# Lead distances of the B-row broadcast pipeline (TensorE spread, ScalarE copy, GpSimd product) in the selective scan

A Trainium2 kernel in raw Bass, reviewed for correctness before it was run.

## The reference

~~~python
import numpy as np
import jax
import jax.numpy as jnp
def _softmax(x, axis=-1):
    return jax.nn.softmax(x, axis=axis)
def _gelu(x):
    return jax.nn.gelu(x, approximate=True)
def _silu(x):
    return jax.nn.silu(x)
def _sigmoid(x):
    return jax.nn.sigmoid(x)
def _layernorm(x, axis=-1, eps=1e-05):
    m = jnp.mean(x, axis=axis, keepdims=True)
    v = jnp.var(x, axis=axis, keepdims=True)
    return (x - m) / jnp.sqrt(v + eps)
def _scatter_add(tgt, idx, src, axis=0):
    return tgt.at[idx].add(src)
def _segment_sum(src, seg, n):
    return jax.ops.segment_sum(src, seg, n)
kernel_name = 'mk_recurrent_d1_jaxref_r8_dfaeb2'
def setup_inputs(seed: int=0):
    np.random.seed(seed)
    _w = jnp.asarray
    def _L0_attn_setup():
        import jax, jax.numpy as jnp
        import numpy as np
        from jax import lax
        D_MODEL, D_STATE, D_CONV, EXPAND = (128, 16, 4, 2)
        D_INNER = D_MODEL * EXPAND
        BATCH, SEQ = (4, 256)
        def _mamba_forward(x, W_in, conv_w, conv_b, W_x, W_dt, b_dt, A_log, D, W_out):
            batch, seq_len, _ = x.shape
            xz = x @ W_in
            x_in, z = jnp.split(xz, 2, axis=-1)
            x_c = lax.conv_general_dilated(x_in.transpose(0, 2, 1), conv_w, window_strides=(1,), padding=[(D_CONV - 1, 0)], feature_group_count=D_INNER, dimension_numbers=('NCH', 'OIH', 'NCH')) + conv_b[None, :, None]
            x_conv = jax.nn.silu(x_c.transpose(0, 2, 1))
            A = -jnp.exp(A_log)
            Bm, Cm = jnp.split(x_conv @ W_x, 2, axis=-1)
            dt = jax.nn.softplus(x_conv @ W_dt + b_dt)
            def step(h, ins):
                u_t, dt_t, B_t, C_t = ins
                dA = jnp.exp(dt_t[:, :, None] * A)
                h = dA * h + (dt_t * u_t)[:, :, None] * B_t[:, None, :]
                y_t = jnp.einsum('bdn,bn->bd', h, C_t)
                return (h, y_t)
            h0 = jnp.zeros((batch, D_INNER, D_STATE), dtype=x.dtype)
            xs = (x_conv.transpose(1, 0, 2), dt.transpose(1, 0, 2), Bm.transpose(1, 0, 2), Cm.transpose(1, 0, 2))
            _, ys = lax.scan(step, h0, xs)
            y = ys.transpose(1, 0, 2)
            y = y + x_conv * D
            y = y * jax.nn.silu(z)
            return y @ W_out
        key = jax.random.key(seed)
        ks = jax.random.split(key, 9)
        s = lambda fan_in: 1.0 / np.sqrt(fan_in)
        return {'x': jax.random.normal(ks[0], (BATCH, SEQ, D_MODEL), dtype=jnp.float32), 'W_in': jax.random.normal(ks[1], (D_MODEL, 2 * D_INNER), dtype=jnp.float32) * s(D_MODEL), 'conv_w': jax.random.normal(ks[2], (D_INNER, 1, D_CONV), dtype=jnp.float32) * s(D_CONV), 'conv_b': jax.random.normal(ks[3], (D_INNER,), dtype=jnp.float32) * 0.01, 'W_x': jax.random.normal(ks[4], (D_INNER, 2 * D_STATE), dtype=jnp.float32) * s(D_INNER), 'W_dt': jax.random.normal(ks[5], (D_INNER, D_INNER), dtype=jnp.float32) * s(D_INNER), 'b_dt': jax.random.normal(ks[6], (D_INNER,), dtype=jnp.float32) * 0.01, 'A_log': jnp.log(jnp.arange(1, D_STATE + 1, dtype=jnp.float32)), 'D': jnp.ones((D_INNER,), dtype=jnp.float32), 'W_out': jax.random.normal(ks[7], (D_INNER, D_MODEL), dtype=jnp.float32) * s(D_INNER)}
    _L0_attn_in = _L0_attn_setup()
    def _L0_ffn_setup():
        import jax, jax.numpy as jnp
        import numpy as np
        B, S, N_EMBD = (4, 512, 128)
        HIDDEN = 4 * N_EMBD
        M_BITS_FC = 3
        M_BITS_PROJ = 3
        BLOCK_K = 32
        def block_quant(v, m_bits, bk):
            *lead, K = v.shape
            vb = v.reshape(*lead, K // bk, bk)
            amax = jnp.max(jnp.abs(vb), axis=-1, keepdims=True)
            tiny = jnp.asarray(2.0 ** (-126), v.dtype)
            e = jnp.floor(jnp.log2(jnp.maximum(amax, tiny)))
            scale = jnp.exp2(e - m_bits)
            q = jnp.round(vb / scale) * scale
            q = vb + jax.lax.stop_gradient(q - vb)
            return q.reshape(v.shape)
        def lowprec_linear(x, w, b, m_bits, bk):
            xq = block_quant(x, m_bits, bk)
            wq = block_quant(w, m_bits, bk)
            return jnp.einsum('bsk,nk->bsn', xq, wq) + b
        key = jax.random.key(seed)
        k0, k1, k2 = jax.random.split(key, 3)
        x = jax.random.normal(k0, (B, S, N_EMBD), jnp.float32)
        w_fc = jax.random.normal(k1, (HIDDEN, N_EMBD), jnp.float32) * (1.0 / np.sqrt(N_EMBD))
        b_fc = jnp.zeros((HIDDEN,), jnp.float32)
        w_proj = jax.random.normal(k2, (N_EMBD, HIDDEN), jnp.float32) * (1.0 / np.sqrt(HIDDEN))
        b_proj = jnp.zeros((N_EMBD,), jnp.float32)
        return {'x': x, 'w_fc': w_fc, 'b_fc': b_fc, 'w_proj': w_proj, 'b_proj': b_proj}
    _L0_ffn_in = _L0_ffn_setup()
    _d = {'L0_attn_x': _L0_attn_in['x'], 'L0_attn_W_in': _L0_attn_in['W_in'], 'L0_attn_conv_w': _L0_attn_in['conv_w'], 'L0_attn_conv_b': _L0_attn_in['conv_b'], 'L0_attn_W_x': _L0_attn_in['W_x'], 'L0_attn_W_dt': _L0_attn_in['W_dt'], 'L0_attn_b_dt': _L0_attn_in['b_dt'], 'L0_attn_A_log': _L0_attn_in['A_log'], 'L0_attn_D': _L0_attn_in['D'], 'L0_attn_W_out': _L0_attn_in['W_out'], 'L0_ffn_w_fc': _L0_ffn_in['w_fc'], 'L0_ffn_b_fc': _L0_ffn_in['b_fc'], 'L0_ffn_w_proj': _L0_ffn_in['w_proj'], 'L0_ffn_b_proj': _L0_ffn_in['b_proj']}
    _x0 = _d['L0_attn_x']
    _d['L0_attn_x'] = jax.random.normal(jax.random.fold_in(jax.random.key(seed), 1), (4, 512, 128), dtype=_x0.dtype)
    del _x0
    return _d
def reference(L0_attn_x, L0_attn_W_in, L0_attn_conv_w, L0_attn_conv_b, L0_attn_W_x, L0_attn_W_dt, L0_attn_b_dt, L0_attn_A_log, L0_attn_D, L0_attn_W_out, L0_ffn_w_fc, L0_ffn_b_fc, L0_ffn_w_proj, L0_ffn_b_proj):
    def _L0_attn_ref(x, W_in, conv_w, conv_b, W_x, W_dt, b_dt, A_log, D, W_out):
        import jax, jax.numpy as jnp
        import numpy as np
        from jax import lax
        D_MODEL, D_STATE, D_CONV, EXPAND = (128, 16, 4, 2)
        D_INNER = D_MODEL * EXPAND
        BATCH, SEQ = (4, 256)
        def _mamba_forward(x, W_in, conv_w, conv_b, W_x, W_dt, b_dt, A_log, D, W_out):
            batch, seq_len, _ = x.shape
            xz = x @ W_in
            x_in, z = jnp.split(xz, 2, axis=-1)
            x_c = lax.conv_general_dilated(x_in.transpose(0, 2, 1), conv_w, window_strides=(1,), padding=[(D_CONV - 1, 0)], feature_group_count=D_INNER, dimension_numbers=('NCH', 'OIH', 'NCH')) + conv_b[None, :, None]
            x_conv = jax.nn.silu(x_c.transpose(0, 2, 1))
            A = -jnp.exp(A_log)
            Bm, Cm = jnp.split(x_conv @ W_x, 2, axis=-1)
            dt = jax.nn.softplus(x_conv @ W_dt + b_dt)
            def step(h, ins):
                u_t, dt_t, B_t, C_t = ins
                dA = jnp.exp(dt_t[:, :, None] * A)
                h = dA * h + (dt_t * u_t)[:, :, None] * B_t[:, None, :]
                y_t = jnp.einsum('bdn,bn->bd', h, C_t)
                return (h, y_t)
            h0 = jnp.zeros((batch, D_INNER, D_STATE), dtype=x.dtype)
            xs = (x_conv.transpose(1, 0, 2), dt.transpose(1, 0, 2), Bm.transpose(1, 0, 2), Cm.transpose(1, 0, 2))
            _, ys = lax.scan(step, h0, xs)
            y = ys.transpose(1, 0, 2)
            y = y + x_conv * D
            y = y * jax.nn.silu(z)
            return y @ W_out
        return _mamba_forward(x, W_in, conv_w, conv_b, W_x, W_dt, b_dt, A_log, D, W_out)
    def _L0_ffn_ref(x, w_fc, b_fc, w_proj, b_proj):
        import jax, jax.numpy as jnp
        import numpy as np
        B, S, N_EMBD = (4, 512, 128)
        HIDDEN = 4 * N_EMBD
        M_BITS_FC = 3
        M_BITS_PROJ = 3
        BLOCK_K = 32
        def block_quant(v, m_bits, bk):
            *lead, K = v.shape
            vb = v.reshape(*lead, K // bk, bk)
            amax = jnp.max(jnp.abs(vb), axis=-1, keepdims=True)
            tiny = jnp.asarray(2.0 ** (-126), v.dtype)
            e = jnp.floor(jnp.log2(jnp.maximum(amax, tiny)))
            scale = jnp.exp2(e - m_bits)
            q = jnp.round(vb / scale) * scale
            q = vb + jax.lax.stop_gradient(q - vb)
            return q.reshape(v.shape)
        def lowprec_linear(x, w, b, m_bits, bk):
            xq = block_quant(x, m_bits, bk)
            wq = block_quant(w, m_bits, bk)
            return jnp.einsum('bsk,nk->bsn', xq, wq) + b
        h = lowprec_linear(x, w_fc, b_fc, M_BITS_FC, BLOCK_K)
        h = jax.nn.gelu(h, approximate=False)
        return lowprec_linear(h, w_proj, b_proj, M_BITS_PROJ, BLOCK_K)
    x = L0_attn_x
    xn = _layernorm(x, axis=-1)
    s = _L0_attn_ref(xn, L0_attn_W_in, L0_attn_conv_w, L0_attn_conv_b, L0_attn_W_x, L0_attn_W_dt, L0_attn_b_dt, L0_attn_A_log, L0_attn_D, L0_attn_W_out)
    g = _silu(_L0_ffn_ref(xn, L0_ffn_w_fc, L0_ffn_b_fc, L0_ffn_w_proj, L0_ffn_b_proj))
    x = x + s * g
    return x
_drawn_inputs = setup_inputs
def setup_inputs(seed=0):
    import zlib
    import numpy as np
    out = dict(_drawn_inputs(seed))
    spreads = {'L0_attn_D': (1.0, 0.569), 'L0_ffn_b_fc': (0.0, 0.1), 'L0_ffn_b_proj': (0.0, 0.1)}
    factors = {'L0_attn_conv_b': 8.0, 'L0_attn_b_dt': 40.79}
    for name, (base, spread) in spreads.items():
        noise = np.random.default_rng([zlib.crc32(name.encode()), seed]).standard_normal(out[name].shape)
        drawn = base * np.exp(spread * noise) if base else spread * noise
        out[name] = jnp.asarray(drawn.astype(out[name].dtype))
    for name, factor in factors.items():
        out[name] = (out[name] * factor).astype(out[name].dtype)
    return out
~~~

## The kernel before

This version passed the check below.

~~~python
import concourse.bass as bass
from concourse import mybir
from contextlib import ExitStack
def mamba_gated_ffn_kernel(
    nc: bass.Bass,
    x: bass.AP,
    W_in: bass.AP,
    conv_w: bass.AP,
    conv_b: bass.AP,
    W_x: bass.AP,
    W_dt: bass.AP,
    b_dt: bass.AP,
    A_log: bass.AP,
    D: bass.AP,
    W_out: bass.AP,
    w_fc: bass.AP,
    b_fc: bass.AP,
    w_proj: bass.AP,
    b_proj: bass.AP,
    out: bass.AP,
):
    f32 = mybir.dt.float32
    i32 = mybir.dt.int32
    bf16 = mybir.dt.bfloat16
    ALU = mybir.AluOpType
    ACT = mybir.ActivationFunctionType
    AXX = mybir.AxisListType.X
    P = 128
    B, S, DM = x.shape
    DI = W_dt.shape[0]
    NH = DI // P
    NS = A_log.shape[0]
    TAPS = conv_w.shape[2]
    PAD = TAPS - 1
    HID = w_fc.shape[0]
    KC = HID // P
    TB = S // P
    NB = B * TB
    QB = 32
    M_BITS = 3
    MAGIC = 1.5 * 2.0 ** (23 - M_BITS)
    EXP_MASK = 0x7F800000
    SIGN_OFF = 0x7FFFFFFF
    TINY = 2.0 ** -126
    EPS = 1e-5
    SPLIT = 3
    R = 2 * NS
    x_v = x.rearrange("b (k p) m -> b p k m", p=P)
    out_v = out.rearrange("b (k p) m -> b p k m", p=P)
    ctx = ExitStack()
    with ctx:
        def sb(name, shape, dt=f32):
            return ctx.enter_context(nc.sbuf_tensor(name, shape, dt))
        def sem(name):
            return ctx.enter_context(nc.semaphore(name))
        win = sb("win", [P, 2 * DI])
        wk = sb("wk", [P, TAPS, DI])
        taps = sb("taps", [P, NH, TAPS])
        cb = sb("cb", [P, NH])
        wx3 = sb("wx3", [P, NH, SPLIT, R])
        wdt = sb("wdt", [P, NH, DI])
        bdt = sb("bdt", [P, NH])
        alog = sb("alog", [P, NS])
        aexp = sb("aexp", [P, NS])
        aneg = sb("aneg", [P, NS])
        dskip = sb("dskip", [P, NH])
        diagd = sb("diagd", [P, NH, P])
        wout = sb("wout", [P, NH, DM])
        wfc = sb("wfc", [P, KC, DM])
        wpj = sb("wpj", [P, HID])
        wam = sb("wam", [P, 2 * HID // QB])
        wmg = sb("wmg", [P, 2 * HID // QB])
        wq = sb("wq", [P, 2, HID], bf16)
        wqT = sb("wqT", [P, 2, HID], bf16)
        bias = sb("bias", [SPLIT, HID + DM])
        bhi = sb("bhi", [SPLIT, 2, HID + DM], bf16)
        bres = sb("bres", [SPLIT, 2, HID + DM])
        later = sb("later", [SPLIT, 2])
        bsp = sb("bsp", [SPLIT, HID + DM], bf16)
        ones3 = sb("ones3", [SPLIT, P], bf16)
        ident = sb("ident", [P, P])
        identb = sb("identb", [P, P], bf16)
        sel = sb("sel", [SPLIT * R, R, P], bf16)
        xt = sb("xt", [P, NB, DM])
        xn = sb("xn", [P, NB, DM])
        stat = sb("stat", [P, NB, 6])
        mv = sb("mv", [P, NB, 2])
        std = sb("std", [P, NB])
        rstd = sb("rstd", [P, NB])
        eps = sb("eps", [P, 2])
        xam = sb("xam", [P, NB * DM // QB])
        xmg = sb("xmg", [P, NB * DM // QB])
        xqs = sb("xqs", [P, 2, NB, DM], bf16)
        xq, xqT = xqs[:, 0, :, :], xqs[:, 1, :, :]
        xnT = sb("xnT", [P, B * (PAD + S)])
        xnTb = xnT[:, :].rearrange("p (b s) -> p b s", b=B)
        xc = sb("xc", [P, NH, B, S])
        sz = sb("sz", [P, NH, B, S])
        dts = sb("dts", [P, NH, B, S])
        spv = sb("spv", [P, NH, B, S])
        dtu = spv
        bct = sb("bct", [2 * R, S])
        parts = sb("parts", [SPLIT * R, B, S], bf16)
        hf = sb("hf", [P, 2, TB, HID])
        ham = sb("ham", [P, 2, TB * HID // QB])
        hmg = sb("hmg", [P, 2, TB * HID // QB])
        hq = sb("hq", [P, 2, TB, HID], bf16)
        hqT = sb("hqT", [P, TB, KC, P], bf16)
        g = xn
        cw = hq[:, 0, :, :].rearrange("p a c -> p (a c)").bitcast(f32)
        wtmp = hqT[:, :, :, :].rearrange("p a c t -> p (a c t)").bitcast(f32)
        RB, RH, RC = 4, 2, 4
        bsb = sb("bsb", [P, RB, S])
        dbu = sb("dbu", [P, RB, NH * S])
        hb = xnT[:, 0:RH * NH * S].rearrange("p (r s) -> p r s", r=RH)
        hc = hf[:, :, :, :].rearrange("p a t m -> p (a t m)").rearrange("p (r s) -> p r s", r=RC)
        xin = dbu[:, :, :].rearrange("p r s -> p (r s)")[:, 0:(B - 1) * NH * (PAD + S)].rearrange(
            "p (b h s) -> p b h s", b=B - 1, h=NH)
        yg = sb("yg", [P, NH, S])
        ps = ctx.enter_context(nc.psum_tensor("ps", [P, 8, S], f32))
        ld_x = [sem(f"ld_x{b}") for b in range(B)]
        ld_in = sem("ld_in")
        ld_w = sem("ld_w")
        s_id = sem("s_id")
        s_ident = sem("s_ident")
        s_sel = sem("s_sel")
        s_wk = sem("s_wk")
        s_wm = sem("s_wm")
        s_hm = sem("s_hm")
        s_dtu = sem("s_dtu")
        s_dbu = sem("s_dbu")
        s_v = sem("s_v")
        s_var = sem("s_var")
        s_xn = sem("s_xn")
        s_xmg = sem("s_xmg")
        s_xq = sem("s_xq")
        s_wmg = sem("s_wmg")
        s_wq = sem("s_wq")
        s_bsp = sem("s_bsp")
        s_aneg = sem("s_aneg")
        s_diag = sem("s_diag")
        s_pad = sem("s_pad")
        s_conv = sem("s_conv")
        s_parts = sem("s_parts")
        s_abs = sem("s_abs")
        s_dt = sem("s_dt")
        s_hmg = sem("s_hmg")
        s_hq = sem("s_hq")
        s_scan = sem("s_scan")
        s_hc = sem("s_hc")
        s_yfree = sem("s_yfree")
        s_og = sem("s_og")
        s_res = sem("s_res")
        s_std = sem("s_std")
        s_tev = sem("s_tev")
        s_u = sem("s_u")
        s_mev = sem("s_mev")
        s_vev = sem("s_vev")
        s_hi = sem("s_hi")
        s_gev = sem("s_gev")
        s_g = sem("s_g")
        s_aexp = sem("s_aexp")
        s_spe = sem("s_spe")
        s_ln = sem("s_ln")
        s_bsb = sem("s_bsb")
        s_da = sem("s_da")
        s_tps = sem("s_tps")
        s_mps = sem("s_mps")
        s_vps = sem("s_vps")
        s_bcps = sem("s_bcps")
        s_gps = sem("s_gps")
        s_bps = sem("s_bps")
        s_cps = sem("s_cps")
        s_sum = sem("s_sum")
        s_ops = sem("s_ops")
        s_out = sem("s_out")
        T_BANK, M_BANK, BC_BANK, V_BANK, G_BANK = (0, 1), (2, 3, 4), (5, 1, 5, 4), (6, 7), 0
        DA_BANK, BB_BANK, CB_BANK, Y_BANK, O_BANK = 0, 3, (4, 5), 6, 2
        CREDIT_SCAN, CREDIT_B, CREDIT_SUM = NH * RB, RB, NH * RC
        CREDIT_DA = CREDIT_SCAN - NH + 1
        LEAD, LEAD_COPY = 4, 2
        GATE_AT, PROJ_AT, FINAL_AT = 1, 3, 9
        SKIP_AT = 9
        SILU_AT, STEPS_AT = 15, 13
        BACK_AT = 0
        BACK_LAG = 4
        T_W, T_XQ = B, B + 2
        M_STEPS = ["in0", "in1", "in2", "in3", "fc0", "fc1", "fc2", "fc3"]
        V_STEPS = ["dt0", "dt1", "dt2", "hq0", "dt3", "hq1", "hq2", "hq3"]
        BACK = 2
        BACK_STEPS = [(b, j) for b in range(BACK, B) for j in range(NH + 1)]
        M_SLOTS, V_SLOTS = 2 * NH, NH
        assert M_SLOTS == TB and V_SLOTS == TB * KC // 8
        def in_part(b, i):
            return (i + NH) % M_SLOTS if b == 0 else i
        def m_slot(step, j):
            return M_SLOTS * M_STEPS.index(step) + j
        def v_slot(step, j):
            return V_SLOTS * V_STEPS.index(step) + j
        def conv_done(b, k, j):
            return ((b - 1) * TAPS + k) * NH + j + 1
        def back_step(n):
            k, off = divmod(n - BACK_AT, 2)
            return BACK_STEPS[k] if off == 0 and 0 <= k < len(BACK_STEPS) else None
        def tbank(i):
            return ps[:, T_BANK[i % 2], :]
        def mbank(i):
            return ps[:, M_BANK[i % 3], :]
        def vbank(i):
            return ps[:, V_BANK[i % 2], :]
        def flat(ap):
            return ap.rearrange("p a c -> p (a c)")
        def blocks(ap):
            return ap.rearrange("p (a c) -> p a c", c=QB)
        def spread(ap):
            return ap.unsqueeze(2).broadcast_to([ap.shape[0], ap.shape[1], QB])
        block = ctx.enter_context(nc.Block())
        IN_LOADS = [
            (win[:, :], W_in),
            (cw, conv_w.rearrange("d o k -> o (d k)").broadcast_to([P, DI * TAPS])),
            (cb[:, :], conv_b.rearrange("(h p) -> p h", p=P)),
            (taps[:, :, :], conv_w.rearrange("(h p) o k -> p h (o k)", p=P)),
        ]
        W_LOADS = [
            (wfc[:, :, :], w_fc.rearrange("(c p) k -> p c k", p=P)),
            (wpj[:, :], w_proj),
            (bias[:, 0:HID], b_fc.unsqueeze(0).broadcast_to([SPLIT, HID])),
            (bias[:, HID:HID + DM], b_proj.unsqueeze(0).broadcast_to([SPLIT, DM])),
            (wdt[:, :, :], W_dt.rearrange("(h p) n -> p h n", p=P)),
            (bdt[:, :], b_dt.rearrange("(h p) -> p h", p=P)),
            (alog[:, :], A_log.unsqueeze(0).broadcast_to([P, NS])),
            (dskip[:, :], D.rearrange("(h p) -> p h", p=P)),
            (wout[:, :, :], W_out.rearrange("(h p) n -> p h n", p=P)),
        ] + [(wx3[:, :, k, :], W_x.rearrange("(h p) n -> p h n", p=P)) for k in range(SPLIT)]
        IN_LOADED, LOADED = 16 * len(IN_LOADS), 16 * len(W_LOADS)
        @block.sync
        def _(sp):
            with nc.allow_non_contiguous_dma(reason="per-channel vectors, one element per partition"):
                sp.dma_start(xt[:, 0:TB, :], x_v[0]).then_inc(ld_x[0], 16)
                for dst, src in IN_LOADS:
                    sp.dma_start(dst, src).then_inc(ld_in, 16)
                for b in range(1, B):
                    sp.dma_start(xt[:, b * TB:(b + 1) * TB, :], x_v[b]).then_inc(ld_x[b], 16)
                for dst, src in W_LOADS:
                    sp.dma_start(dst, src).then_inc(ld_w, 16)
            for b in range(B):
                sp.wait_ge(s_res, b + 1)
                sp.dma_start(out_v[b], xt[:, b * TB:(b + 1) * TB, :]).then_inc(s_out, 16)
            sp.wait_ge(s_out, 16 * B)
        @block.gpsimd
        def _(pool):
            pool.memset(ident[:, :], 0.0).then_inc(s_id, 1)
            pool.memset(ones3[:, :], 1.0).then_inc(s_id, 1)
            pool.wait_ge(s_id, 1)
            pool.affine_select(out=ident[:, :], in_=ident[:, :], compare_op=ALU.not_equal, fill=1.0, base=0,
                               pattern=[[-1, P]], channel_multiplier=1).then_inc(s_ident, 1)
            pool.wait_ge(s_ident, 1)
            pool.tensor_copy(identb[:, :], ident[:, :]).then_inc(s_ident, 1)
            pool.wait_ge(ld_in, IN_LOADED)
            pool.tensor_tensor(wk[:, :, :], win[:, 0:DI].unsqueeze(1).broadcast_to([P, TAPS, DI]),
                               cw.rearrange("p (d k) -> p k d", k=TAPS), ALU.mult).then_inc(s_wk, 1)
            pool.wait_ge(s_wmg, 1)
            pool.tensor_tensor(blocks(wtmp[:, 0:HID]), blocks(flat(wfc[:, :, :])), spread(wmg[:, 0:HID // QB]),
                               ALU.add).then_inc(s_wm, 1)
            pool.tensor_tensor(blocks(wtmp[:, HID:2 * HID]), blocks(wpj[:, :]), spread(wmg[:, HID // QB:]),
                               ALU.add).then_inc(s_wm, 1)
            pool.memset(sel[:, :, :], 0.0).then_inc(s_id, 1)
            pool.wait_ge(s_id, 3)
            for k in range(SPLIT):
                pool.affine_select(out=sel[:, :, :], in_=sel[:, :, :], compare_op=ALU.not_equal, fill=1.0,
                                   base=-R * k, pattern=[[-1, R], [0, P]], channel_multiplier=1).then_inc(s_sel, 1)
                pool.wait_ge(s_sel, k + 1)
            for b in range(B):
                pool.wait_ge(s_hmg, b + 1)
                pool.tensor_tensor(blocks(flat(hf[:, b % 2, :, :])), blocks(flat(hf[:, b % 2, :, :])), spread(hmg[:, b % 2, :]),
                                   ALU.add).then_inc(s_hm, 1)
                if b == 0:
                    pool.wait_ge(s_wk, 1)
                if b >= 2:
                    pool.wait_ge(s_vps, v_slot(f"hq{b - 2}", V_SLOTS - 1) + 1)
                pool.wait_ge(s_hm, b + 1)
                pool.tensor_tensor(blocks(flat(hq[:, b % 2, :, :])), blocks(flat(hf[:, b % 2, :, :])),
                                   spread(hmg[:, b % 2, :]), ALU.subtract).then_inc(s_hq, 1)
            def dbu_unit(b, n, unit, ready):
                pool.wait_ge(s_dtu, ready)
                pool.wait_ge(s_bsb, unit)
                pool.tensor_tensor(dbu[:, n % RB, :].rearrange("p (h s) -> p h s", h=NH), dtu[:, :, b, :],
                                   bsb[:, n % RB, :].unsqueeze(1).broadcast_to([P, NH, S]),
                                   ALU.mult).then_inc(s_dbu, 1)
            for n in range(NS):
                dbu_unit(0, n, n + 1, 1)
            with pool.Fori(1, B) as b:
                for n in range(NS):
                    dbu_unit(b, n, pool.snap(pool.to_reg(b * NS + (n + 1))), B)
        @block.scalar
        def _(act):
            act.wait_ge(s_pad, 2)
            act.activation(eps[:, 1:2], eps[:, 0:1], ACT.Sqrt).then_inc(s_std, 1)
            def deviation(b):
                act.wait_ge(s_var, b + 1)
                act.activation(std[:, b * TB:(b + 1) * TB], mv[:, b * TB:(b + 1) * TB, 1], ACT.Sqrt,
                               bias=eps[:, 0:1]).then_inc(s_std, 1)
            def t_out(i, dst, src):
                act.wait_ge(s_tps, i + 1)
                act.activation(dst, src, ACT.Copy).then_inc(s_tev, 1)
            def x_out(b):
                t_out(b, xnTb[:, b, PAD:PAD + S], tbank(b))
            def silus(b):
                for at in range(2 * NH):
                    i, j = m_slot(f"in{b}", at), in_part(b, at)
                    act.wait_ge(s_mps, i + 1)
                    if j < NH and b >= 1:
                        act.activation(xin[:, b - 1, j, PAD:PAD + S], mbank(i), ACT.Copy).then_inc(s_mev, 1)
                    elif j < NH:
                        act.activation(xc[:, j, b, :], mbank(i), ACT.Silu, bias=cb[:, j:j + 1]).then_inc(s_mev, 1)
                    else:
                        act.activation(sz[:, j - NH, b, :], mbank(i), ACT.Silu).then_inc(s_mev, 1)
            def conv_silu(b):
                for j in range(NH):
                    act.wait_ge(s_conv, conv_done(b, TAPS - 1, j))
                    act.activation(xc[:, j, b, :], xc[:, j, b, :], ACT.Silu, bias=cb[:, j:j + 1]).then_inc(s_u, 1)
            def gelus(b):
                if b >= 2:
                    act.wait_ge(s_hq, b - 1)
                for j in range(TB):
                    i = m_slot(f"fc{b}", j)
                    act.wait_ge(s_mps, i + 1)
                    act.activation(hf[:, b % 2, j, :], mbank(i), ACT.Gelu).then_inc(s_mev, 1)
            def hq_out(b, j):
                i = v_slot(f"hq{b}", j)
                src = vbank(i) if b < BACK else ps[:, O_BANK, :]
                act.wait_ge(s_vps, i + 1)
                act.activation(hqT[:, 2 * j:2 * j + 2, :, :],
                               src.bitcast(bf16).rearrange("p (a c t) -> p a c t", a=2, c=KC),
                               ACT.Copy).then_inc(s_vev, 1)
            def g_out(b):
                act.wait_ge(s_gps, b + 1)
                act.activation(g[:, b * TB:(b + 1) * TB, :],
                               ps[:, G_BANK if b < BACK else O_BANK, :].rearrange("p (a c) -> p a c", c=DM),
                               ACT.Copy).then_inc(s_gev, 1)
            def bc_out(b):
                act.wait_ge(s_bcps, b + 1)
                act.activation(parts[:, b, :], ps[0:SPLIT * R, BC_BANK[b], :], ACT.Copy).then_inc(s_hi, 1)
            def dt_out(b):
                for j in range(NH):
                    i = v_slot(f"dt{b}", j)
                    act.wait_ge(s_vps, i + 1)
                    act.activation(spv[:, j, b, :], vbank(i), ACT.Identity, bias=bdt[:, j:j + 1]).then_inc(s_vev, 1)
            def sp_exp(b):
                act.wait_ge(s_abs, b + 1)
                act.activation(dts[:, :, b, :], dts[:, :, b, :], ACT.Exp, scale=-1.0).then_inc(s_spe, 1)
            def sp_ln(b):
                act.wait_ge(s_spe, b + 1)
                act.activation(dts[:, :, b, :], dts[:, :, b, :], ACT.Ln, bias=1.0).then_inc(s_ln, 1)
            def silu_ffn():
                act.wait_ge(s_gev, B)
                act.activation(g[:, :, :], g[:, :, :], ACT.Silu).then_inc(s_g, 1)
            def b_copy(unit, n):
                act.wait_ge(s_bps, unit + 1)
                act.activation(bsb[:, n % RB, :], ps[:, BB_BANK, :], ACT.Copy).then_inc(s_bsb, 1)
            deviation(0)
            x_out(0)
            deviation(1)
            x_out(1)
            deviation(2)
            deviation(3)
            act.wait_ge(ld_in, IN_LOADED)
            silus(0)
            x_out(2)
            silus(1)
            x_out(3)
            silus(2)
            silus(3)
            for k in range(2):
                t_out(T_W + k, wqT[:, k, :], tbank(T_W + k).bitcast(bf16)[:, 0:HID])
            for b in range(B):
                t_out(T_XQ + b, xqT[:, b * TB:(b + 1) * TB, :],
                      tbank(T_XQ + b).bitcast(bf16)[:, 0:S].rearrange("p (a c) -> p a c", c=P))
            conv_silu(1)
            gelus(0)
            gelus(1)
            act.wait_ge(ld_w, LOADED)
            dt_out(0)
            bc_out(0)
            conv_silu(2)
            conv_silu(3)
            dt_out(1)
            gelus(2)
            dt_out(2)
            gelus(3)
            for j in range(V_SLOTS):
                hq_out(0, j)
            bc_out(1)
            dt_out(3)
            act.activation(aexp[:, :], alog[:, :], ACT.Exp).then_inc(s_aexp, 1)
            sp_exp(0)
            g_out(0)
            sp_exp(1)
            sp_exp(2)
            for j in range(V_SLOTS):
                hq_out(1, j)
            sp_exp(3)
            sp_ln(0)
            bc_out(2)
            g_out(1)
            sp_ln(1)
            b_copy(0, 0)
            sp_ln(2)
            bc_out(3)
            b_copy(1, 1)
            sp_ln(3)
            def batch(b, last, reg):
                for n in range(NS):
                    ahead = n + LEAD_COPY
                    if not (reg or last) and back_step(n - BACK_LAG):
                        batch_of, j = back_step(n - BACK_LAG)
                        if j < V_SLOTS:
                            hq_out(batch_of, j)
                        else:
                            g_out(batch_of)
                    if n == SILU_AT and not (reg or last):
                        silu_ffn()
                    if ahead < NS or not last:
                        b_copy(b * NS + ahead, ahead)
                    for j in range(NH):
                        seen = b * (NH * NS) + (NH * n + j + CREDIT_DA)
                        if reg:
                            seen = act.snap(act.to_reg(seen))
                        act.wait_ge(s_aneg, 1)
                        act.wait_ge(s_scan, seen)
                        act.activation(ps[:, DA_BANK + j, 1:S], dts[:, j, b, 1:S], ACT.Exp,
                                       scale=aneg[:, n:n + 1]).then_inc(s_da, 1)
            act.wait_ge(s_dt, 1)
            batch(0, False, False)
            act.wait_ge(s_dt, B)
            with act.Fori(1, B - 1) as b:
                batch(b, False, True)
            batch(B - 1, True, False)
        @block.vector
        def _(v):
            chain = [0]
            def link(ins):
                chain[0] += 1
                ins.then_inc(s_v, 1)
            def linked():
                v.wait_ge(s_v, chain[0])
            v.memset(xnTb[:, :, 0:PAD], 0.0).then_inc(s_pad, 1)
            v.memset(xin[:, :, :, 0:PAD], 0.0)
            v.memset(eps[:, 0:1], EPS).then_inc(s_pad, 1)
            def stats(b):
                v.wait_ge(ld_x[b], 16)
                for k in range(b * TB, (b + 1) * TB):
                    link(v.bn_stats(stat[:, k, :], xt[:, k, :]))
                linked()
                for k in range(b * TB, (b + 1) * TB):
                    last = v.bn_aggr(mv[:, k, :], stat[:, k, :])
                last.then_inc(s_var, 1)
            def normalise(b):
                v.wait_ge(s_std, b + 2)
                link(v.reciprocal(rstd[:, b * TB:(b + 1) * TB], std[:, b * TB:(b + 1) * TB]))
                v.wait_ge(s_var, b + 1)
                linked()
                for k in range(b * TB, (b + 1) * TB):
                    v.tensor_scalar(xn[:, k, :], xt[:, k, :], mv[:, k, 0:1], rstd[:, k:k + 1],
                                    ALU.subtract, ALU.mult).then_inc(s_xn, 1)
            for b in range(B):
                stats(b)
                normalise(b)
            def exponent(am, mg, done):
                link(v.tensor_scalar(am.bitcast(i32), am.bitcast(i32), EXP_MASK, None, ALU.bitwise_and))
                linked()
                v.tensor_scalar(mg, am, TINY, MAGIC, ALU.max, ALU.mult).then_inc(done, 1)
            v.wait_ge(ld_w, LOADED)
            link(v.tensor_reduce(wam[:, 0:HID // QB], blocks(flat(wfc[:, :, :])), AXX, ALU.max,
                                 apply_absolute_value=True))
            link(v.tensor_reduce(wam[:, HID // QB:], blocks(wpj[:, :]), AXX, ALU.max, apply_absolute_value=True))
            linked()
            exponent(wam[:, :], wmg[:, :], s_wmg)
            v.wait_ge(s_xn, NB)
            link(v.tensor_reduce(xam[:, :], blocks(flat(xn[:, :, :])), AXX, ALU.max, apply_absolute_value=True))
            linked()
            exponent(xam[:, :], xmg[:, :], s_xmg)
            v.wait_ge(s_xmg, 1)
            link(v.tensor_tensor(blocks(flat(hf[:, 0, :, :])), blocks(flat(xn[:, :, :])), spread(xmg[:, :]), ALU.add))
            linked()
            v.tensor_tensor(blocks(flat(xq)), blocks(flat(hf[:, 0, :, :])), spread(xmg[:, :]), ALU.subtract).then_inc(s_xq, 1)
            v.wait_ge(s_wm, 2)
            v.wait_ge(s_wmg, 1)
            for k in range(2):
                v.tensor_tensor(blocks(wq[:, k, :]), blocks(wtmp[:, k * HID:(k + 1) * HID]),
                                spread(wmg[:, k * (HID // QB):(k + 1) * (HID // QB)]),
                                ALU.subtract).then_inc(s_wq, 1)
            v.wait_ge(s_ident, 1)
            link(v.tensor_scalar(later[:, 0:1], ident[0:SPLIT, 0:1], 1.0, None, ALU.subtract))
            link(v.tensor_scalar(later[:, 1:2], ident[0:SPLIT, 2:3], -1.0, None, ALU.mult))
            res = bias
            for k in range(SPLIT - 1):
                link(v.tensor_copy(bhi[:, k, :], res[:, :] if k == 0 else res))
                linked()
                link(v.scalar_tensor_tensor(bres[:, k, :], bhi[:, k, :], later[:, k:k + 1],
                                            res[:, :] if k == 0 else res, ALU.mult, ALU.add))
                linked()
                res = bres[:, k, :]
            v.tensor_copy(bsp[:, :], res).then_inc(s_bsp, 1)
            def conv(b):
                for k in range(TAPS):
                    for j in range(NH):
                        src = xin[:, b - 1, j, k:k + S]
                        if k == 0:
                            v.wait_ge(s_mev, m_slot(f"in{b}", j) + 1)
                            ins = v.tensor_scalar(xc[:, j, b, :], src, taps[:, j, 0:1], None, ALU.mult)
                        else:
                            v.wait_ge(s_conv, conv_done(b, k - 1, j))
                            ins = v.scalar_tensor_tensor(xc[:, j, b, :], src, taps[:, j, k:k + 1], xc[:, j, b, :],
                                                         ALU.mult, ALU.add)
                        ins.then_inc(s_conv, 1)
            for k in range(NH):
                diag = v.tensor_scalar(diagd[:, k, :], ident[:, :], dskip[:, k:k + 1], None, ALU.mult)
            diag.then_inc(s_diag, 1)
            def hidden_exponents(b):
                v.wait_ge(s_mev, m_slot(f"fc{b}", TB - 1) + 1)
                link(v.tensor_reduce(ham[:, b % 2, :], blocks(flat(hf[:, b % 2, :, :])), AXX, ALU.max,
                                     apply_absolute_value=True))
                if b >= 2:
                    v.wait_ge(s_hq, b - 1)
                linked()
                exponent(ham[:, b % 2, :], hmg[:, b % 2, :], s_hmg)
            def split(b):
                v.wait_ge(s_hi, b + 1)
                link(v.tensor_tensor(bct[:, :], ps[0:2 * R, BC_BANK[b], :], parts[0:2 * R, b, :], ALU.subtract))
                linked()
                link(v.tensor_copy(parts[0:2 * R, b, :], bct[:, :]))
                linked()
                link(v.tensor_tensor(bct[0:R, :], bct[0:R, :], parts[0:R, b, :], ALU.subtract))
                linked()
                v.tensor_copy(parts[0:R, b, :], bct[0:R, :]).then_inc(s_parts, 1)
            def magnitude(b):
                v.wait_ge(s_vev, v_slot(f"dt{b}", NH - 1) + 1)
                v.tensor_scalar(dts[:, :, b, :].bitcast(i32), spv[:, :, b, :].bitcast(i32), SIGN_OFF, None,
                                ALU.bitwise_and).then_inc(s_abs, 1)
            def time_steps(b):
                v.wait_ge(s_ln, b + 1)
                v.scalar_tensor_tensor(dts[:, :, b, :], spv[:, :, b, :], 0.0, dts[:, :, b, :],
                                       ALU.max, ALU.add).then_inc(s_dt, 1)
                v.wait_ge(s_dt, b + 1)
                v.tensor_tensor(dtu[:, :, b, :], dts[:, :, b, :], xc[:, :, b, :], ALU.mult).then_inc(s_dtu, 1)
            conv(1)
            conv(2)
            hidden_exponents(0)
            conv(3)
            hidden_exponents(1)
            magnitude(0)
            split(0)
            magnitude(1)
            hidden_exponents(2)
            magnitude(2)
            hidden_exponents(3)
            v.wait_ge(s_parts, 1)
            split(1)
            magnitude(3)
            v.wait_ge(s_aexp, 1)
            v.tensor_scalar(aneg[:, :], aexp[:, :], -1.0, None, ALU.mult).then_inc(s_aneg, 1)
            time_steps(0)
            v.wait_ge(s_parts, 2)
            split(2)
            v.wait_ge(s_gev, BACK)
            v.wait_ge(s_parts, 2)
            v.memset(ps[:, DA_BANK:DA_BANK + NH, 0:1], 0.0).then_inc(s_scan, CREDIT_SCAN)
            v.memset(yg[:, 0, 0:1], 0.0).then_inc(s_dbu, CREDIT_B)
            v.memset(yg[:, 0, 1:2], 0.0).then_inc(s_yfree, NH)
            v.memset(yg[:, 0, 2:3], 0.0).then_inc(s_sum, CREDIT_SUM)
            v.wait_ge(s_parts, B - 1)
            split(B - 1)
            v.wait_ge(s_mev, M_SLOTS * len(M_STEPS))
            def scan(b, n, j):
                if j == 0:
                    v.wait_ge(s_dbu, b * NS + n + 1 + CREDIT_B)
                v.wait_ge(s_da, b * (NH * NS) + NH * n + j + 1)
                v.tensor_tensor_scan(hb[:, n % RH, j * S:(j + 1) * S], ps[:, DA_BANK + j, :],
                                     dbu[:, n % RB, j * S:(j + 1) * S],
                                     0.0, ALU.mult, ALU.add).then_inc(s_scan, 1)
            def product(b, n):
                v.wait_ge(s_cps, b * NS + n + 1)
                v.wait_ge(s_scan, b * (NH * NS) + NH * (n + 1) + CREDIT_SCAN)
                v.wait_ge(s_sum, b * (NH * NS) + NH * (n + 1))
                v.tensor_tensor(hc[:, n % RC, :].rearrange("p (h s) -> p h s", h=NH),
                                hb[:, n % RH, :].rearrange("p (h s) -> p h s", h=NH),
                                ps[:, CB_BANK[n % 2], :].unsqueeze(1).broadcast_to([P, NH, S]),
                                ALU.mult).then_inc(s_hc, 1)
            def gate(b):
                v.wait_ge(s_sum, (b + 1) * (NH * NS) + CREDIT_SUM)
                for j in range(NH):
                    v.tensor_tensor(yg[:, j, :], sz[:, j, b, :], ps[:, Y_BANK + j, :], ALU.mult).then_inc(s_yfree, 1)
            def final(b):
                v.wait_ge(s_g, 1)
                v.wait_ge(s_ops, b * TB + TB)
                gb, xb = g[:, bass.ds(b * TB, TB), :], xt[:, bass.ds(b * TB, TB), :]
                v.tensor_tensor(gb, gb, ps[:, O_BANK, :].rearrange("p (a c) -> p a c", c=DM),
                                ALU.mult).then_inc(s_og, 1)
                v.wait_ge(s_og, b + 1)
                v.tensor_tensor(xb, xb, gb, ALU.add).then_inc(s_res, 1)
            def batch(b, first):
                for n in range(NS):
                    if n >= RH or not first:
                        v.wait_ge(s_hc, b * NS + (n - RH) + 1)
                    for j in range(NH):
                        scan(b, n, j)
                    if n >= 1:
                        product(b, n - 1)
                    elif not first:
                        product(b - 1, NS - 1)
                    if first and n == 0:
                        time_steps(1)
                    if first and n == STEPS_AT:
                        for later_batch in range(2, B):
                            time_steps(later_batch)
                    if n == GATE_AT and not first:
                        gate(b - 1)
                    if n == FINAL_AT and not first:
                        final(b - 1)
            batch(0, True)
            with v.Fori(1, B) as b:
                batch(b, False)
            product(B - 1, NS - 1)
            gate(B - 1)
            final(B - 1)
        @block.tensor
        def _(pe):
            def x_turn(b):
                pe.wait_ge(s_xn, TB * (b + 1))
                if b >= 2:
                    pe.wait_ge(s_tev, b - 1)
                for k in range(TB):
                    mm = pe.transpose(tbank(b)[:, k * P:(k + 1) * P], xn[:, b * TB + k, :], ident[:, :])
                mm.then_inc(s_tps, 1)
            def m_free(i):
                if i >= len(M_BANK):
                    pe.wait_ge(s_mev, i - len(M_BANK) + 1)
            def v_free(i):
                if i >= len(V_BANK):
                    pe.wait_ge(s_vev, i - len(V_BANK) + 1)
            def in_proj(b):
                pe.wait_ge(s_tev, b + 1)
                for at in range(2 * NH):
                    i, j = m_slot(f"in{b}", at), in_part(b, at)
                    m_free(i)
                    if j < NH and b == 0:
                        if j == 0:
                            pe.wait_ge(s_wk, 1)
                        for k in range(TAPS):
                            mm = pe.matmul(mbank(i), wk[:, k, j * P:(j + 1) * P], xnTb[:, b, k:k + S],
                                           start=(k == 0), stop=(k == TAPS - 1))
                    else:
                        mm = pe.matmul(mbank(i), win[:, j * P:(j + 1) * P], xnTb[:, b, PAD:PAD + S],
                                       start=True, stop=True)
                    mm.then_inc(s_mps, 1)
            def turn(i, srcs):
                pe.wait_ge(s_tev, i - 1)
                dst = tbank(i).bitcast(bf16)
                for k, src in enumerate(srcs):
                    mm = pe.transpose(dst[:, k * P:(k + 1) * P], src, identb[:, :])
                mm.then_inc(s_tps, 1)
            def fc(b):
                pe.wait_ge(s_tev, T_XQ + b + 1)
                for j in range(TB):
                    i = m_slot(f"fc{b}", j)
                    m_free(i)
                    pe.matmul(mbank(i), ones3[:, :], bsp[:, 0:HID], start=True, stop=False)
                    pe.matmul(mbank(i), xqT[:, b * TB + j, :], wqT[:, 0, :], start=False,
                              stop=True).then_inc(s_mps, 1)
            def hq_turn(b, j):
                pe.wait_ge(s_hq, b + 1)
                i = v_slot(f"hq{b}", j)
                if b < BACK:
                    v_free(i)
                    dst = vbank(i).bitcast(bf16)
                else:
                    pe.wait_ge(s_vev, i)
                    pe.wait_ge(s_gev, b)
                    dst = ps[:, O_BANK, :].bitcast(bf16)
                for a in range(2):
                    for c in range(KC):
                        o = (a * KC + c) * P
                        mm = pe.transpose(dst[:, o:o + P], hq[:, b % 2, 2 * j + a, c * P:(c + 1) * P], identb[:, :])
                mm.then_inc(s_vps, 1)
            def proj(b):
                pe.wait_ge(s_vev, v_slot(f"hq{b}", V_SLOTS - 1) + 1)
                if b >= 1:
                    pe.wait_ge(s_gev, b)
                else:
                    pe.wait_ge(s_tev, T_XQ + B)
                for t in range(TB):
                    dst = ps[:, G_BANK if b < BACK else O_BANK, t * DM:(t + 1) * DM]
                    pe.matmul(dst, ones3[:, :], bsp[:, HID:HID + DM], start=True, stop=False)
                    for c in range(KC):
                        mm = pe.matmul(dst, hqT[:, t, c, :], wqT[:, 1, c * P:(c + 1) * P],
                                       start=False, stop=(c == KC - 1))
                mm.then_inc(s_gps, 1)
            def u_ready(b):
                if b >= 1:
                    pe.wait_ge(s_u, NH * b)
                else:
                    pe.wait_ge(s_mev, m_slot(f"in{b}", 2 * NH - 1) + 1)
            def bc(b):
                u_ready(b)
                if b >= 2:
                    pe.wait_ge(s_parts, b - 1)
                for k in range(NH):
                    mm = pe.matmul(ps[0:SPLIT * R, BC_BANK[b], :], wx3[:, k, :, :].rearrange("p a r -> p (a r)"),
                                   xc[:, k, b, :], start=(k == 0), stop=(k == NH - 1))
                mm.then_inc(s_bcps, 1)
            def dt(b):
                u_ready(b)
                for j in range(NH):
                    i = v_slot(f"dt{b}", j)
                    v_free(i)
                    for k in range(NH):
                        mm = pe.matmul(vbank(i), wdt[:, k, j * P:(j + 1) * P], xc[:, k, b, :],
                                       start=(k == 0), stop=(k == NH - 1))
                    mm.then_inc(s_vps, 1)
            def spread_b(b, n):
                pe.matmul(ps[:, BB_BANK, :], sel[:, n, :], parts[:, b, :], start=True, stop=True).then_inc(s_bps, 1)
            pe.wait_ge(s_ident, 2)
            x_turn(0)
            x_turn(1)
            pe.wait_ge(ld_in, IN_LOADED)
            in_proj(0)
            x_turn(2)
            in_proj(1)
            x_turn(3)
            in_proj(2)
            in_proj(3)
            for k in range(2):
                pe.wait_ge(s_wq, k + 1)
                turn(T_W + k, [wq[:, k, c * P:(c + 1) * P] for c in range(KC)])
            pe.wait_ge(s_xq, 1)
            for b in range(B):
                turn(T_XQ + b, [xq[:, b * TB + k, :] for k in range(TB)])
            pe.wait_ge(s_bsp, 1)
            pe.wait_ge(s_id, 2)
            fc(0)
            fc(1)
            dt(0)
            bc(0)
            dt(1)
            fc(2)
            dt(2)
            fc(3)
            for j in range(V_SLOTS):
                hq_turn(0, j)
            bc(1)
            dt(3)
            proj(0)
            for j in range(V_SLOTS):
                hq_turn(1, j)
            bc(2)
            proj(1)
            pe.wait_ge(s_mev, M_SLOTS * len(M_STEPS))
            pe.wait_ge(s_parts, 1)
            pe.wait_ge(s_sel, SPLIT)
            spread_b(0, 0)
            bc(3)
            pe.wait_ge(s_bsb, 1)
            spread_b(0, 1)
            def spread_c(b, n):
                pe.matmul(ps[:, CB_BANK[n % 2], :], sel[:, NS + n, :], parts[:, b, :],
                          start=True, stop=True).then_inc(s_cps, 1)
            def skip(b, j):
                pe.matmul(ps[:, Y_BANK + j, :], diagd[:, j, :], xc[:, j, b, :], start=False, stop=False,
                          skip_group_check=True)
            def add_up(n, j):
                pe.matmul(ps[:, Y_BANK + j, :], ident[:, :], hc[:, n % RC, j * S:(j + 1) * S],
                          start=(n == 0), stop=(n == NS - 1), skip_group_check=True).then_inc(s_sum, 1)
            def out_proj(b, t):
                pe.wait_ge(s_yfree, (b + 2) * NH)
                for k in range(NH):
                    mm = pe.matmul(ps[:, O_BANK, t * DM:(t + 1) * DM], yg[:, k, t * P:(t + 1) * P],
                                   wout[:, k, :], start=(k == 0), stop=(k == NH - 1))
                mm.then_inc(s_ops, 1)
            def batch(b, last, first=False):
                for n in range(NS):
                    ahead = n + len(CB_BANK)
                    if ahead < NS or not last:
                        pe.wait_ge(s_hc, b * NS + (n + 1))
                        spread_c(b + ahead // NS, ahead % NS)
                    ahead = n + LEAD
                    if ahead < NS or not last:
                        pe.wait_ge(s_bsb, b * NS + ahead)
                        spread_b(b + ahead // NS, ahead % NS)
                    if n == 0:
                        pe.wait_ge(s_yfree, (b + 1) * NH)
                    for j in range(NH):
                        pe.wait_ge(s_hc, b * NS + (n + 1))
                        add_up(n, j)
                    if SKIP_AT <= n < SKIP_AT + NH:
                        skip(b, n - SKIP_AT)
                    if first and back_step(n):
                        batch_of, j = back_step(n)
                        if j < V_SLOTS:
                            hq_turn(batch_of, j)
                        else:
                            proj(batch_of)
                    if PROJ_AT <= n < PROJ_AT + TB and not first:
                        out_proj(b - 1, n - PROJ_AT)
            for n in range(LEAD_COPY, LEAD):
                pe.wait_ge(s_bsb, n)
                spread_b(0, n)
                if n == LEAD_COPY:
                    pe.wait_ge(s_parts, B)
                    for m in range(len(CB_BANK)):
                        spread_c(0, m)
            pe.wait_ge(s_vev, v_slot(f"hq{BACK}", 0))
            pe.wait_ge(s_diag, 1)
            batch(0, False, first=True)
            with pe.Fori(1, B - 1) as b:
                batch(b, False)
            batch(B - 1, True)
            for t in range(TB):
                out_proj(B - 1, t)
_INS = ['L0_attn_x', 'L0_attn_W_in', 'L0_attn_conv_w', 'L0_attn_conv_b', 'L0_attn_W_x', 'L0_attn_W_dt',
        'L0_attn_b_dt', 'L0_attn_A_log', 'L0_attn_D', 'L0_attn_W_out', 'L0_ffn_w_fc', 'L0_ffn_b_fc',
        'L0_ffn_w_proj', 'L0_ffn_b_proj']
_OUTS = [((4, 512, 128), 'float32')]
def kernel(**inputs):
    import numpy as _np
    import concourse.bacc as _bacc
    from concourse import mybir as _mybir
    from concourse.bass_utils import run_bass_kernel_spmd as _run
    nc = _bacc.Bacc("TRN2", target_bir_lowering=False, num_devices=1)
    arrays, args = {}, []
    for name in _INS:
        a = _np.ascontiguousarray(inputs[name])
        arrays[f"in_{name}_dram"] = a
        args.append(nc.dram_tensor(f"in_{name}_dram", a.shape, _mybir.dt.from_np(a.dtype), kind="ExternalInput").ap())
    for i, (shape, dtype) in enumerate(_OUTS):
        dt = _mybir.dt.from_np(_np.dtype(dtype))
        args.append(nc.dram_tensor(f"out_{i}_dram", shape, dt, kind="ExternalOutput").ap())
    mamba_gated_ffn_kernel(nc, *args)
    r = _run(nc, [arrays], core_ids=[0])
    got = tuple(r.results[0][f"out_{i}_dram"] for i in range(len(_OUTS)))
    return got[0]
~~~

## The change

The scan broadcasts each B row over the partitions with a matmul into one PSUM bank, copies it to a four-slot SBUF ring on ScalarE, and multiplies it by `dtu` on GpSimd. The change retunes how far ahead the stages run: TensorE issues its spreads five units ahead instead of four, and ScalarE copies one unit ahead instead of two. The aim is for ScalarE to reach each step's exponentials with less copying in front of them. The fill-in that issues the first C spreads stays at unit 2.

~~~diff
--- before.py
+++ after.py
@@ -177,9 +177,9 @@
         T_BANK, M_BANK, BC_BANK, V_BANK, G_BANK = (0, 1), (2, 3, 4), (5, 1, 5, 4), (6, 7), 0
         DA_BANK, BB_BANK, CB_BANK, Y_BANK, O_BANK = 0, 3, (4, 5), 6, 2
         CREDIT_SCAN, CREDIT_B, CREDIT_SUM = NH * RB, RB, NH * RC
         CREDIT_DA = CREDIT_SCAN - NH + 1
-        LEAD, LEAD_COPY = 4, 2
+        LEAD, LEAD_COPY = 5, 1
         GATE_AT, PROJ_AT, FINAL_AT = 1, 3, 9
         SKIP_AT = 9
         SILU_AT, STEPS_AT = 15, 13
         BACK_AT = 0
@@ -804,9 +804,9 @@
                         out_proj(b - 1, n - PROJ_AT)
             for n in range(LEAD_COPY, LEAD):
                 pe.wait_ge(s_bsb, n)
                 spread_b(0, n)
-                if n == LEAD_COPY:
+                if n == 2:
                     pe.wait_ge(s_parts, B)
                     for m in range(len(CB_BANK)):
                         spread_c(0, m)
             pe.wait_ge(s_vev, v_slot(f"hq{BACK}", 0))
~~~

## The check

The check is the build for the chip, then a run in the instruction-level simulator with its race detector on. The run must end, and the outputs must be finite and agree with the reference within bounds. The ways it can end:

A. it passes
B. a data race: two accesses to the same memory (SBUF, PSUM or DRAM) that nothing orders, a PSUM bank conflict among them
C. a semaphore race: a wait that different increments can meet, or an increment or clear that is not ordered with a wait and can change what the wait sees
D. deadlock or hang: instructions wait on each other for ever, whether the build finds the cycle, the simulator stops, or the run times out
E. NaN or inf turns up in an output or on the way
F. wrong values: finite, but they differ from the reference by more than the check allows
G. a read of memory that was never written or still holds another tile's data, or an access out of bounds
H. the build refuses the kernel: no space, an operand or instruction that the hardware rules do not allow, or a check of the builder such as low-precision accumulation
I. the chip stops the program with an error

## The review, before the run

The change touches one chain. `spread_b` on PE writes `ps[:, BB_BANK, :]` (bank 3) and increments `s_bps`. `b_copy` on ACT reads that bank into `bsb[:, n % RB, :]` and increments `s_bsb`. `dbu_unit` on Pool waits for `s_bsb` and reads the slot. Bank 3 is a single buffer, so spread k must follow copy k-1, and copy k must follow spread k.

**Steady state, taking one spread and one copy per unit.**
- Ring reuse is safe. At step n ACT copies unit n+1 over the slot of unit n-3. The last exponential of step n-1 waited for `s_scan` at 2n+6, which less the credit of 8 means scans through unit n-2 are done.
- `dbu` reuse is safe. The copy of unit m now follows scans through m-3, while slot m%4 only needs m-4.
- There is no deadlock. PE step n waits for `s_bsb >= n+5`, the copy at ACT step n+3. That copy needs scans through n+1, and DVE issues those before product n, which PE has already awaited.
- The back-end steps fit. ACT step n waits for the PE step n-4 turn, whose `s_bsb` wait is n+1. ACT has exactly n+1 copies by then, so the slack is zero but sufficient.
- The last batch is guarded by `ahead < NS or not last` on both sides.
- `spread_c(0, 0)` and `spread_c(0, 1)` still follow `pe.wait_ge(s_parts, B)`.

**Prologue, the place that deserves the least trust.** The fixed prologue still covers units 0 and 1. PE runs `spread_b(0, 0)`, `bc(3)`, `pe.wait_ge(s_bsb, 1)`, `spread_b(0, 1)`. ACT runs `b_copy(0, 0)` and later `b_copy(1, 1)`. That matched `LEAD_COPY = 2`. With `LEAD_COPY = 1`:
- PE's fill loop `for n in range(LEAD_COPY, LEAD)` is now 1, 2, 3, 4, so unit 1 is spread a second time.
- ACT's batch 0 at n = 0 has `ahead` = 1, so `b_copy(1, 1)` also runs a second time.

PE's order is u0, u1, u1, u2, u3 and so on. The second u1 waits only for `pe.wait_ge(s_bsb, 1)`, which the copy of unit 0 already met. ACT's first copy of unit 1 waits for `s_bps >= 2`, which the first u1 meets. The repeated matmul therefore writes bank 3 while ACT may be reading it, and no semaphore separates them. The repeated data being equal does not help: the Trainium skill's PSUM page says a TensorE write and a ScalarE read of one bank and quadrant at the same time is a collision.

**The offset persists.** Both counters now run one ahead of their unit numbers.
- PE spreads u2 on `s_bsb >= 2`, met by the first copy of u1. ACT's second copy of u1 waits only for `s_bps >= 2`, so it may read u2, or race with its write, and put it in slot 1.
- The copy of u2 waits for `s_bps >= 3`, met by the repeated u1. Spread u3 waits for `s_bsb >= 3`, met by the repeated copy. These two are unordered as well.
- Pool's unit 1 waits for `s_bsb >= 2`, so it can read slot 1 while the repeated copy rewrites it.
- Pool's unit 2 waits for `s_bsb >= 3`, before the real copy of unit 2 is guaranteed. Slot 2 may even be unwritten then.

Without the detector, wrong B rows would enter the scan. The earliest conflict is the repeated u1 write against the first copy of unit 1, ahead of Pool's reads of units 1 and 2. Each counter has one in-order incrementer, so this is a data race and not a semaphore race. Surplus increments cannot block a wait, so a hang is unlikely. No operand shape or allocation changes.

A 2%, B 86%, C 2%, D 2%, E 1%, F 4%, G 2%, H 0.5%, I 0.5%.

Forecast: B

## The result

The version failed with a data race.

~~~text
PsumBankConflict: PSUM bank conflict (core 0): Activation READ(ps) and the earlier PE WRITE(ps) both use PSUM bank 3, partitions 0-31, and nothing orders them: the earlier instruction is PE instruction #193 and engine Activation is only synchronized with PE instructions through #192. Two engines may not access one 2048-byte PSUM bank within the same 32-partition quadrant at the same time, reads included and whether or not their bytes overlap (here partitions 0-127 on PE and 0-127 on Activation): the bank is one single-ported RAM per partition and the hardware does not arbitrate. On trn2 the NEFF runs to completion and NRT reports TRAINIUM_NC_ERROR_TYPE_PSUM_COLLISION (NRT_EXEC_COMPLETED_WITH_ERR, code 1004), a colliding read can return corrupted data and a colliding Activation or DVE write is mostly dropped; measured for every pairing of a PE write, an Activation read or write and a DVE read or write in one block, clean across quadrants and across banks. Order the two with a semaphore wait, or put them on different banks. (neuron-cc's scheduler fences such pairs, in a pass concourse does not run; Tile serializes the accesses to each PSUM bank.)
Prior Instruction I-2087 :  PE Matmult wait:S[s_bsb]>=1 out=[dt.float32@ps_set+1536:[[4096, 128], [1, 512]]] in=[dt.bfloat16@parts_set:[[2048, 96], [1, 512]], dt.bfloat16@sel_set+128:[[4096, 96], [1, 128]]] start_tensor_calc=True stop_tensor_calc=True tile_size=(128, 128) tile_position=(0, 0)  update:S[s_bps]++1
Current Instruction I-470 : ACT Activation wait:S[s_bps]>=2 out=[dt.float32@bsb_set+512:[[2048, 128], [1, 512]]] in=[dt.float32@ps_set+1536:[[4096, 128], [1, 512]], 0, 1, 0] func=ActivationFunctionType.Copy  update:S[s_bsb]++1
~~~

## The repair

A later version passed the same check. Against the failing version:

~~~diff
--- before.py
+++ after.py
@@ -178,7 +178,7 @@
         DA_BANK, BB_BANK, CB_BANK, Y_BANK, O_BANK = 0, 3, (4, 5), 6, 2
         CREDIT_SCAN, CREDIT_B, CREDIT_SUM = NH * RB, RB, NH * RC
         CREDIT_DA = CREDIT_SCAN - NH + 1
-        LEAD, LEAD_COPY = 5, 1
+        LEAD, LEAD_COPY = 6, 2
         GATE_AT, PROJ_AT, FINAL_AT = 1, 3, 9
         SKIP_AT = 9
         SILU_AT, STEPS_AT = 15, 13
~~~

## Why

**The fault.** `LEAD, LEAD_COPY = 5, 1` changes where two pieces of code begin, but the prologue in front of them is written out by hand for units 0 and 1.

On TensorE the prologue issues `spread_b(0, 0)`, `bc(3)`, `pe.wait_ge(s_bsb, 1)`, `spread_b(0, 1)`. The fill loop `for n in range(LEAD_COPY, LEAD):` now runs 1, 2, 3, 4, so its first trip spreads unit 1 again. On ScalarE the prologue has `b_copy(0, 0)` and `b_copy(1, 1)`. In batch 0 at n = 0, `ahead = n + LEAD_COPY` is 1, so unit 1 is copied again too.

**From there to the message.** `s_bps` is 1 after `spread_b(0, 0)`, 2 after the prologue's `spread_b(0, 1)`, and 3 after the repeat in the fill loop. Both copies of unit 1 wait for `s_bps >= 2`, which orders them after the prologue's unit 1 and no further.

The repeat waits only for `s_bsb >= 1`, which the copy of unit 0 already meets. So neither side waits for the other, and both use `ps[:, BB_BANK, :]`, bank 3.

The message fits this:
- `sel_set+128` with 128 columns per row of `sel` is row 1.
- `bsb_set+512` is slot 1.
- The ScalarE instruction waits for `S[s_bps]>=2` and is synchronised "through #192", which is the second incrementer of `s_bps`, the prologue's unit 1. #193 is then the repeat.

After this point both counters stand one ahead of the unit numbers. Later waits of the form `s_bsb >= unit` or `s_bps >= unit + 1` no longer name the right event, so more pairs of spread and copy are unordered, and Pool can read a slot too early. The run stopped before showing any of that.

**The repair.** The one changed line is `LEAD, LEAD_COPY = 6, 2`. The 2 is the cure. The fill loop starts at unit 2 and ScalarE's first copy inside `batch` is unit 2, so each unit has exactly one spread and one copy. Spread k waits for `s_bsb >= k`, and copy k waits for `s_bps >= k + 1`. The order is real; the check is not merely silenced.

The 6 does not remove the race. It keeps the new distance of four between the leads, where the passing version before had two. That is as far as the back-end steps allow: in batch 0, ScalarE step n waits for a turn from TensorE step n - 4, which sits behind `s_bsb >= n - 4 + LEAD`. ScalarE has issued n + `LEAD_COPY` copies by then, and 6 - 4 equals 2.

The line `if n == 2:` stays, and under this repair equals `n == LEAD_COPY`; it has nothing to do with the fault. `5, 2` should also be ordered, not run. Keeping `LEAD_COPY = 1` and dropping unit 1 from both prologues would also remove the repeat, not run.

**Not settled.** The first and the second copy of unit 1 have the same operands and the same wait, so the message alone does not say which of them is the ScalarE instruction printed. By the code it is most likely the first, which comes earlier on ScalarE and is already unordered with the repeat. The explanation is the same for either.

## On a chip

Yes, it could do harm. The Trainium skill's PSUM page reports that a TensorE write and a ScalarE read of one bank and quadrant at the same time raise `PSUM_COLLISION`, and that the colliding read mostly returns wrong data. By the code, the counters that run one ahead could also let wrong B rows into the scan even where the accesses do not overlap; no chip run is shown.

## The review in hindsight

The review was right, in the letter and in the place. The step that decided it was comparing the fixed prologue with the loops that the constant governs: "PE's fill loop `for n in range(LEAD_COPY, LEAD)` is now 1, 2, 3, 4, so unit 1 is spread a second time", and the same for `b_copy(1, 1)` on ScalarE. It then took the actual wait values, `s_bsb >= 1` and `s_bps >= 2`, and found both already met, which is exactly the pair of waits in the tool's message.

Its steady-state section assumed one spread and one copy per unit and said so, so its checks there hold for the design. For the repaired version the numbers shift and have to be redone: with `LEAD_COPY = 2` the copy of unit m follows scans through m-4, which is just what slot m%4 needs, and the back-end steps again have zero slack. It also gave a sound reason for choosing a data race over a semaphore race.

Its statement that the earliest conflict is against the first copy of unit 1 follows from the code: that copy comes before the second on ScalarE and is already unordered with the repeat. The message fits it, but does not by itself tell the two copies apart.

## What to carry to other kernels

When a change moves a pipeline distance that sets where a loop begins, list the units that the hand-written prologue already issues and check on every engine that the loop starts at the next one. A unit issued twice also shifts a counting semaphore: every later wait of the form `>= unit` is then met one event early. For a single PSUM bank passed between two engines, write out the increments in order and check that each write waits for the read before it, and each read for its own write; the Trainium skill's PSUM page reports the collision whether the two touch the same bytes or disjoint columns of the bank, and makes no exception for equal data.
